# A change to a kernel

A Trainium2 kernel in Tile. Each change is traced through the code before it is run; then its result is given, and at the end why.

## The kernel

This version passes the check below.

~~~python
from contextlib import ExitStack
import concourse.bass as bass
import concourse.tile as tile
from concourse import mybir
from concourse.masks import make_identity
from concourse._compat import with_exitstack
F32 = mybir.dt.float32
AF = mybir.ActivationFunctionType
ALU = mybir.AluOpType
AX = mybir.AxisListType
PSUM = bass.MemoryType.PSUM
P = 128
EPS = 1e-5
@with_exitstack
def kernel_body(
    ctx: ExitStack,
    tc: tile.TileContext,
    x: bass.AP,
    ctx_in: bass.AP,
    g_xattn: bass.AP,
    g_ffn: bass.AP,
    ln_gamma: bass.AP,
    ln_beta: bass.AP,
    w_q: bass.AP,
    w_kv: bass.AP,
    w_out: bass.AP,
    b_out: bass.AP,
    gate: bass.AP,
    gate_w: bass.AP,
    gate_b: bass.AP,
    expert_w: bass.AP,
    expert_b: bass.AP,
    out: bass.AP,
):
    nc = tc.nc
    B, S, D = x.shape
    SK = ctx_in.shape[1]
    INNER = w_q.shape[1]
    DH = 64
    H = INNER // DH
    NPAIR = H // 2
    NC = D // P
    NE = expert_w.shape[0]
    NG = gate_w.shape[0]
    KM = 64
    SL = 16
    KR = SK - KM
    assert 0 < KR < SL and NPAIR * P == INNER and NPAIR == 8
    MAIN = H * KM
    REST = H * SL
    COLS = MAIN + REST
    NKC = COLS // P
    ONE = MAIN + KR
    ONE_PAIR = 0
    TPB = S // P
    NT = B * TPB
    SCALE = DH ** -0.5
    xf = x.flatten_outer_dims().rearrange("(t p) d -> t p d", p=P)
    of = out.flatten_outer_dims().rearrange("(t p) d -> t p d", p=P)
    const = ctx.enter_context(tc.tile_pool(name="const", bufs=1))
    ps_s = ctx.enter_context(tc.tile_pool(name="ps_s", bufs=1, space=PSUM))
    ps_t = ctx.enter_context(tc.tile_pool(name="ps_t", bufs=2, space=PSUM))
    ps_m = ctx.enter_context(tc.tile_pool(name="ps_m", bufs=3, space=PSUM))
    def tr_tile(name):
        return ps_t.tile([P, 4, P], F32, tag="tr", name=name)
    def mm_tile(name):
        return ps_m.tile([P, 512], F32, tag="mm", name=name)
    ident = const.tile([P, P], F32, name="ident")
    make_identity(nc, ident)
    eps_t = const.tile([P, 1], F32, name="eps_t")
    nc.gpsimd.memset(eps_t, EPS)
    revidx = const.tile([P, NG], F32, name="revidx")
    for e in range(NG):
        nc.gpsimd.memset(revidx[:, e : e + 1], float(NG - e))
    onehot = const.tile([P, 2 * SL], F32, name="onehot")
    nc.gpsimd.memset(onehot, 0.0)
    nc.gpsimd.memset(onehot[0:1, KR : KR + 1], 1.0)
    attn = const.tile([P, COLS], F32, name="attn")
    nc.gpsimd.memset(attn[:, MAIN:], 0.0)
    nc.gpsimd.memset(attn[:, ONE : ONE + 1], 1.0)
    blk = const.tile([P, NPAIR, P + 2 * SL], F32, name="blk")
    nc.gpsimd.memset(blk, 0.0)
    gam = const.tile([P, NC], F32, name="gam")
    bet = const.tile([P, NC], F32, name="bet")
    gates = const.tile([P, 3], F32, name="gates")
    gbias = const.tile([P, NG], F32, name="gbias")
    bout = const.tile([P, D], F32, name="bout")
    nc.gpsimd.memset(bout, 0.0)
    ebias = const.tile([NE, D], F32, name="ebias")
    gwT = const.tile([P, NC, NG], F32, name="gwT")
    nc.gpsimd.dma_start(gam, ln_gamma.rearrange("(c p) -> p c", p=P))
    nc.gpsimd.dma_start(bet, ln_beta.rearrange("(c p) -> p c", p=P))
    for n, g in enumerate((g_xattn, gate, g_ffn)):
        nc.gpsimd.dma_start(gates[:, n : n + 1], g.partition_broadcast(P))
    nc.gpsimd.dma_start(gbias, gate_b.partition_broadcast(P))
    nc.gpsimd.dma_start(bout[0:1, :], b_out.unsqueeze(0))
    nc.gpsimd.dma_start(ebias, expert_b)
    tg = const.tile([P, 3], F32, name="tg")
    nc.scalar.activation(tg, gates, AF.Tanh)
    gx = const.tile([P, 1], F32, name="gx")
    nc.vector.tensor_mul(gx, tg[:, 0:1], tg[:, 1:2])
    gf = tg[:, 2:3]
    kT = const.tile([P, NPAIR, B * SK], F32, name="kT")
    vT = const.tile([P, NPAIR, B * SK], F32, name="vT")
    wqT = const.tile([P, NPAIR, D], F32, name="wqT")
    wout = const.tile([P, NPAIR, D], F32, name="wout")
    we = [const.tile([P, NC, D], F32, name=f"we{e}") for e in range(NE)]
    m_sb = const.tile([P, NC, COLS], F32, name="m_sb")
    vw = const.tile([P, NKC, D], F32, name="vw")
    with tc.tile_pool(name="setup", bufs=1) as sp, tc.tile_pool(name="wstream", bufs=4) as wsp:
        cn = sp.tile([SK, B, D], F32, name="cn")
        nc.sync.dma_start(cn, ctx_in.rearrange("b k d -> k b d"))
        cT = sp.tile([P, NC, B * SK], F32, name="cT")
        for c in range(NC):
            ptr = tr_tile(f"ctr{c}")
            for b in range(B):
                nc.tensor.transpose(
                    ptr[:, b, :SK], cn[:, b, c * P : (c + 1) * P], ident[:SK, :SK]
                )
            nc.vector.tensor_copy(
                cT[:, c, :].rearrange("p (b k) -> p b k", b=B), ptr[:, :, :SK]
            )
        for s in range(INNER // P):
            w = wsp.tile([P, NC, 2 * P], F32, tag="ws", name=f"wkv{s}")
            nc.sync.dma_start(
                w, w_kv[:, s * 2 * P : (s + 1) * 2 * P].rearrange("(c p) n -> p c n", p=P)
            )
            for half in range(2):
                j = 2 * s + half
                pk = mm_tile(f"pkv{j}")
                for c in range(NC):
                    nc.tensor.matmul(
                        pk[:, : B * SK],
                        w[:, c, half * P : (half + 1) * P],
                        cT[:, c, :],
                        start=(c == 0),
                        stop=(c == NC - 1),
                    )
                dst = kT[:, j, :] if j < NPAIR else vT[:, j - NPAIR, :]
                if half:
                    nc.vector.tensor_copy(dst, pk[:, : B * SK])
                else:
                    nc.scalar.copy(dst, pk[:, : B * SK])
        for c in range(NC):
            w = wsp.tile([P, INNER], F32, tag="ws", name=f"wq{c}")
            nc.sync.dma_start(w, w_q[c * P : (c + 1) * P, :])
            for g in range(NPAIR // 4):
                ptr = tr_tile(f"qtr{c}_{g}")
                for jj in range(4):
                    j = 4 * g + jj
                    nc.tensor.transpose(ptr[:, jj, :], w[:, j * P : (j + 1) * P], ident)
                nc.vector.tensor_copy(
                    wqT[:, 4 * g : 4 * g + 4, c * P : (c + 1) * P], ptr
                )
        nc.sync.dma_start(wout, w_out.rearrange("(j p) n -> p j n", p=P))
        gwn = sp.tile([NG, D], F32, name="gwn")
        nc.gpsimd.dma_start(gwn, gate_w)
        ptr = tr_tile("gtr")
        for c in range(NC):
            nc.tensor.transpose(
                ptr[:, c, :NG], gwn[:, c * P : (c + 1) * P], ident[:NG, :NG]
            )
        nc.vector.tensor_copy(gwT, ptr[:, :, :NG])
    work = ctx.enter_context(tc.tile_pool(name="work", bufs=2))
    small = ctx.enter_context(tc.tile_pool(name="small", bufs=3))
    def fill_blk(b, src):
        k0 = b * SK
        for hh in range(2):
            r = slice(hh * DH, (hh + 1) * DH)
            nc.gpsimd.tensor_copy(
                blk[r, :, hh * KM : (hh + 1) * KM], src[r, :, k0 : k0 + KM]
            )
            nc.gpsimd.tensor_copy(
                blk[r, :, P + hh * SL : P + hh * SL + KR], src[r, :, k0 + KM : k0 + SK]
            )
    def build_m(b):
        fill_blk(b, kT)
        for c in range(NC):
            cs = slice(c * P, (c + 1) * P)
            for q in range(2):
                pm = mm_tile(f"pm{b}_{c}_{q}")
                for jj in range(4):
                    j = 4 * q + jj
                    nc.tensor.matmul(
                        pm[:, jj * P : (jj + 1) * P],
                        wqT[:, j, cs],
                        blk[:, j, :P],
                        start=True,
                        stop=True,
                    )
                nc.scalar.copy(m_sb[:, c, q * 512 : (q + 1) * 512], pm)
            pm = mm_tile(f"pm{b}_{c}_r")
            for j in range(NPAIR):
                nc.tensor.matmul(
                    pm[:, j * 2 * SL : (j + 1) * 2 * SL],
                    wqT[:, j, cs],
                    blk[:, j, P:],
                    start=True,
                    stop=True,
                )
            nc.scalar.copy(m_sb[:, c, MAIN:], pm[:, :REST])
    def build_vw(b):
        fill_blk(b, vT)
        for j in range(NPAIR):
            pv = mm_tile(f"pv{b}_{j}")
            nc.tensor.matmul(pv, blk[:, j, :P], wout[:, j, :], start=True, stop=True)
            nc.scalar.copy(vw[:, j, :], pv)
        for q in range(2):
            pv = mm_tile(f"pvr{b}_{q}")
            for jj in range(4):
                j = 4 * q + jj
                with_bias = j == ONE_PAIR
                rows = pv[jj * 2 * SL : (jj + 1) * 2 * SL, :]
                nc.tensor.matmul(
                    rows, blk[:, j, P:], wout[:, j, :], start=True, stop=not with_bias
                )
                if with_bias:
                    nc.tensor.matmul(rows, onehot, bout, start=False, stop=True)
            nc.scalar.copy(vw[:, NPAIR + q, :], pv)
    def layernorm(dst, src, name):
        st = small.tile([P, 6], F32, tag="st", name=f"st_{name}")
        nc.vector.bn_stats(st, src)
        mv = small.tile([P, 2], F32, tag="mv", name=f"mv_{name}")
        nc.vector.bn_aggr(mv, st)
        sd = small.tile([P, 1], F32, tag="sd", name=f"sd_{name}")
        nc.scalar.activation(sd, mv[:, 1:2], AF.Sqrt, bias=eps_t)
        rs = small.tile([P, 1], F32, tag="rs", name=f"rs_{name}")
        nc.vector.reciprocal(rs, sd)
        nc.vector.tensor_scalar(dst, src, mv[:, 0:1], rs, ALU.subtract, ALU.mult)
    xs, xnTs, x1s, hTs, cws = {}, {}, {}, {}, {}
    def load_x(i):
        xt = work.tile([P, D], F32, tag="x", name=f"x_{i}", bufs=3)
        nc.sync.dma_start(xt, xf[i])
        xs[i] = xt
    def prep(i):
        y = work.tile([P, D], F32, tag="y", name=f"y_{i}", bufs=1)
        layernorm(y, xs[i], f"a{i}")
        layernorm(y, y, f"b{i}")
        ptr = tr_tile(f"xtr{i}")
        for c in range(NC):
            nc.tensor.transpose(ptr[:, c, :], y[:, c * P : (c + 1) * P], ident)
        xnT = work.tile([P, NC, P], F32, tag="xnT", name=f"xnT_{i}", bufs=1)
        for c in range(NC):
            nc.scalar.activation(
                xnT[:, c, :],
                ptr[:, c, :],
                AF.Identity,
                bias=bet[:, c : c + 1],
                scale=gam[:, c : c + 1],
            )
        xnTs[i] = xnT
    def heads(t, n0, n1, width):
        return t[:, n0:n1].rearrange("p (h k) -> p h k", k=width)
    def scores_softmax(i):
        xnT = xnTs.pop(i)
        sc = ps_s.tile([P, COLS], F32, tag="sc", name=f"sc_{i}")
        for n0 in range(0, COLS, 512):
            n1 = min(n0 + 512, COLS)
            for c in range(NC):
                nc.tensor.matmul(
                    sc[:, n0:n1],
                    xnT[:, c, :],
                    m_sb[:, c, n0:n1],
                    start=(c == 0),
                    stop=(c == NC - 1),
                )
        s_main, a_main = heads(sc, 0, MAIN, KM), heads(attn, 0, MAIN, KM)
        s_rest = heads(sc, MAIN, COLS, SL)[:, :, :KR]
        a_rest = heads(attn, MAIN, COLS, SL)[:, :, :KR]
        mx = small.tile([P, H], F32, tag="mx", name=f"mx_{i}")
        mr = small.tile([P, H], F32, tag="mr", name=f"mr_{i}")
        nc.vector.tensor_reduce(mx, s_main, AX.X, ALU.max)
        nc.vector.tensor_reduce(mr, s_rest, AX.X, ALU.max)
        nc.vector.tensor_tensor(mx, mx, mr, ALU.max)
        for a, s, w in ((a_main, s_main, KM), (a_rest, s_rest, KR)):
            nc.vector.tensor_tensor(
                a, s, mx.unsqueeze(2).to_broadcast([P, H, w]), ALU.subtract
            )
            nc.scalar.activation(a, a, AF.Exp, scale=SCALE)
        sm = small.tile([P, H], F32, tag="sm", name=f"sm_{i}")
        sr = small.tile([P, H], F32, tag="sr", name=f"sr_{i}")
        nc.vector.tensor_reduce(sm, a_main, AX.X, ALU.add)
        nc.vector.tensor_reduce(sr, a_rest, AX.X, ALU.add)
        nc.vector.tensor_tensor(sm, sm, sr, ALU.add)
        ri = small.tile([P, H], F32, tag="ri", name=f"ri_{i}")
        nc.vector.reciprocal(ri, sm)
        for a, w in ((a_main, KM), (a_rest, KR)):
            nc.vector.tensor_tensor(
                a, a, ri.unsqueeze(2).to_broadcast([P, H, w]), ALU.mult
            )
    def attend(i):
        aTs = []
        for k0 in range(0, NKC, 4):
            n = min(4, NKC - k0)
            ptr = tr_tile(f"atr{i}_{k0}")
            for k in range(n):
                nc.tensor.transpose(
                    ptr[:, k, :], attn[:, (k0 + k) * P : (k0 + k + 1) * P], ident
                )
            aT = work.tile([P, 4, P], F32, tag="aT", name=f"aT_{i}_{k0}", bufs=3)
            nc.scalar.copy(aT[:, :n, :], ptr[:, :n, :])
            aTs.append(aT)
        po = mm_tile(f"po{i}")
        for k in range(NKC):
            nc.tensor.matmul(
                po, aTs[k // 4][:, k % 4, :], vw[:, k, :], start=(k == 0), stop=(k == NKC - 1)
            )
        x1 = work.tile([P, D], F32, tag="x1", name=f"x1_{i}", bufs=3)
        nc.vector.scalar_tensor_tensor(x1, po, gx, xs.pop(i), ALU.mult, ALU.add)
        x1s[i] = x1
    def norm_h(i):
        h = work.tile([P, D], F32, tag="h", name=f"h_{i}", bufs=1)
        layernorm(h, x1s[i], f"h{i}")
        ptr = tr_tile(f"htr{i}")
        for c in range(NC):
            nc.tensor.transpose(ptr[:, c, :], h[:, c * P : (c + 1) * P], ident)
        hT = work.tile([P, NC, P], F32, tag="hT", name=f"hT_{i}")
        nc.scalar.copy(hT, ptr)
        hTs[i] = hT
    def route(i):
        hT = hTs[i]
        pg = mm_tile(f"pg{i}")
        for c in range(NC):
            nc.tensor.matmul(
                pg[:, :NG], hT[:, c, :], gwT[:, c, :], start=(c == 0), stop=(c == NC - 1)
            )
        def t10(tag):
            return small.tile([P, NG], F32, tag=tag, name=f"{tag}_{i}")
        def t1(tag):
            return small.tile([P, 1], F32, tag=tag, name=f"{tag}_{i}")
        lg, p, c1, c2, s1, p2 = (t10(t) for t in ("lg", "p", "c1", "c2", "s1", "p2"))
        nm, se, rse, m1, b1, m2, b2, dn, dz, rd = (
            t1(t) for t in ("nm", "se", "rse", "m1", "b1", "m2", "b2", "dn", "dz", "rd")
        )
        nc.vector.tensor_tensor(lg, pg[:, :NG], gbias, ALU.add)
        nc.vector.tensor_reduce(nm, lg, AX.X, ALU.max, negate=True)
        nc.scalar.activation(p, lg, AF.Exp, bias=nm)
        nc.vector.tensor_reduce(se, p, AX.X, ALU.add)
        nc.vector.reciprocal(rse, se)
        nc.vector.tensor_scalar(p, p, rse, None, ALU.mult)
        nc.vector.tensor_reduce(m1, p, AX.X, ALU.max)
        nc.vector.scalar_tensor_tensor(c1, p, m1, revidx, ALU.is_equal, ALU.mult)
        nc.vector.tensor_reduce(b1, c1, AX.X, ALU.max)
        nc.vector.tensor_scalar(s1, c1, b1, None, ALU.is_equal)
        nc.vector.scalar_tensor_tensor(p2, s1, -2.0, p, ALU.mult, ALU.add)
        nc.vector.tensor_reduce(m2, p2, AX.X, ALU.max)
        nc.vector.scalar_tensor_tensor(c2, p2, m2, revidx, ALU.is_equal, ALU.mult)
        nc.vector.tensor_reduce(b2, c2, AX.X, ALU.max)
        nc.vector.scalar_tensor_tensor(s1, c2, b2, s1, ALU.is_equal, ALU.add)
        cw = small.tile([P, NE], F32, tag="cw", name=f"cw_{i}")
        nc.vector.tensor_tensor(cw, s1[:, :NE], p[:, :NE], ALU.mult)
        nc.vector.tensor_reduce(dn, cw, AX.X, ALU.add)
        nc.vector.tensor_scalar(dz, dn, 0.0, None, ALU.is_le)
        nc.vector.tensor_tensor(dn, dn, dz, ALU.add)
        nc.vector.reciprocal(rd, dn)
        nc.vector.tensor_scalar(cw, cw, rd, gf, ALU.mult, ALU.mult)
        cws[i] = cw
    def expert_bias(i):
        ptr = tr_tile(f"wtr{i}")
        nc.tensor.transpose(ptr[:NE, 0, :], cws[i], ident)
        cwT = small.tile([NE, P], F32, tag="cwT", name=f"cwT_{i}")
        nc.scalar.copy(cwT, ptr[:NE, 0, :])
        pb = mm_tile(f"pb{i}")
        nc.tensor.matmul(pb, cwT, ebias, start=True, stop=True)
        nc.vector.tensor_tensor(x1s[i], pb, x1s[i], ALU.add)
    def experts(i, es):
        for e in es:
            pe = mm_tile(f"pe{i}_{e}")
            for c in range(NC):
                nc.tensor.matmul(
                    pe, hTs[i][:, c, :], we[e][:, c, :], start=(c == 0), stop=(c == NC - 1)
                )
            nc.vector.scalar_tensor_tensor(
                x1s[i], pe, cws[i][:, e : e + 1], x1s[i], ALU.mult, ALU.add
            )
    load_x(0)
    load_x(1)
    for e in range(NE):
        nc.scalar.dma_start(we[e], expert_w[e].rearrange("(c p) n -> p c n", p=P))
    prep(0)
    build_m(0)
    build_vw(0)
    for i in range(NT + 1):
        last = i % TPB == TPB - 1 and i < NT - 1
        if i + 2 < NT:
            load_x(i + 2)
        if i < NT:
            scores_softmax(i)
            if last:
                build_m(i // TPB + 1)
        if i > 0:
            expert_bias(i - 1)
            experts(i - 1, range(NE // 2))
        if i < NT:
            attend(i)
            if last:
                build_vw(i // TPB + 1)
        if i + 1 < NT:
            prep(i + 1)
        if i < NT:
            norm_h(i)
        if i > 0:
            experts(i - 1, range(NE // 2, NE))
            nc.sync.dma_start(of[i - 1], x1s.pop(i - 1))
            hTs.pop(i - 1), cws.pop(i - 1)
        if i < NT:
            route(i)
_INS = [
    'x', 'ctx_1024', 'g_xattn', 'g_ffn', 'L0_xattn_ln_gamma', 'L0_xattn_ln_beta',
    'L0_xattn_w_q', 'L0_xattn_w_kv', 'L0_xattn_w_out', 'L0_xattn_b_out', 'L0_xattn_gate',
    'L0_ffn_gate_w', 'L0_ffn_gate_b', 'L0_ffn_expert_w', 'L0_ffn_expert_b',
]
_OUTS = [((4, 2048, 512), 'float32')]
def kernel(**inputs):
    import numpy as _np
    import concourse.bacc as _bacc
    import concourse.tile as _tile
    from concourse import mybir as _mybir
    from concourse.bass_utils import run_bass_kernel_spmd as _run
    nc = _bacc.Bacc("TRN2", target_bir_lowering=False, num_devices=1)
    arrays, args = {}, []
    for name in _INS:
        a = _np.ascontiguousarray(inputs[name])
        arrays[f"in_{name}_dram"] = a
        args.append(nc.dram_tensor(f"in_{name}_dram", a.shape, _mybir.dt.from_np(a.dtype), kind="ExternalInput").ap())
    for i, (shape, dtype) in enumerate(_OUTS):
        dt = _mybir.dt.from_np(_np.dtype(dtype))
        args.append(nc.dram_tensor(f"out_{i}_dram", shape, dt, kind="ExternalOutput").ap())
    with _tile.TileContext(nc) as tc:
        kernel_body(tc, *args)
    r = _run(nc, [arrays], core_ids=[0])
    got = tuple(r.results[0][f"out_{i}_dram"] for i in range(len(_OUTS)))
    return got[0]
~~~

## The check

Each version is built for the chip and then run in the instruction-level simulator with its race detector on. The run must end, and the outputs must be finite and agree with the reference within bounds. A version can fail by a data race, a semaphore race, a deadlock, NaN or inf, wrong values, a read of memory that it has not written, or a refusal by the build. The simulator fills memory that was never written with NaN and refuses most reads of bytes that still belong to an earlier tile. Tile gives a tile its slot at its first write; tiles of one tag take their slots in the order in which the code first writes them, while other ready work may be reordered; a deadlock over slots is found when the kernel is built.

## Change 1, to the kernel above

~~~diff
--- before.py
+++ after.py
@@ -5,10 +5,14 @@
 from concourse.masks import make_identity
 from concourse._compat import with_exitstack
 F32 = mybir.dt.float32
+BF16 = mybir.dt.bfloat16
+I32 = mybir.dt.int32
+U32 = mybir.dt.uint32
 AF = mybir.ActivationFunctionType
 ALU = mybir.AluOpType
 AX = mybir.AxisListType
 PSUM = bass.MemoryType.PSUM
+ENG = mybir.EngineType
 P = 128
 EPS = 1e-5
 @with_exitstack
@@ -42,25 +46,31 @@
     NC = D // P
     NE = expert_w.shape[0]
     NG = gate_w.shape[0]
-    KM = 64
-    SL = 16
-    KR = SK - KM
-    assert 0 < KR < SL and NPAIR * P == INNER and NPAIR == 8
-    MAIN = H * KM
-    REST = H * SL
-    COLS = MAIN + REST
-    NKC = COLS // P
-    ONE = MAIN + KR
-    ONE_PAIR = 0
+    assert NPAIR * P == INNER and NPAIR == 8
+    W2 = 2 * SK
+    COLS = H * SK
+    NKC = -(-(COLS + 1) // P)
+    KLAST = COLS + 1 - (NKC - 1) * P
+    PADC = NKC * P
     TPB = S // P
     NT = B * TPB
+    T = NT * P
     SCALE = DH ** -0.5
+    ROW = 528
+    NRB = 6
+    CAP = T
+    NROWS = NE * CAP
+    BIG = 4 * NROWS
+    NS = NT + NE
+    GAP = W2 + P
     xf = x.flatten_outer_dims().rearrange("(t p) d -> t p d", p=P)
-    of = out.flatten_outer_dims().rearrange("(t p) d -> t p d", p=P)
+    of = out.flatten_outer_dims()
+    oft = of.rearrange("(t p) d -> t p d", p=P)
     const = ctx.enter_context(tc.tile_pool(name="const", bufs=1))
     ps_s = ctx.enter_context(tc.tile_pool(name="ps_s", bufs=1, space=PSUM))
     ps_t = ctx.enter_context(tc.tile_pool(name="ps_t", bufs=2, space=PSUM))
     ps_m = ctx.enter_context(tc.tile_pool(name="ps_m", bufs=3, space=PSUM))
+    hb = [tc.dram_tile([NROWS + 1, ROW], I32, name=f"hb{k}") for k in range(2)]
     def tr_tile(name):
         return ps_t.tile([P, 4, P], F32, tag="tr", name=name)
     def mm_tile(name):
@@ -69,24 +79,51 @@
     make_identity(nc, ident)
     eps_t = const.tile([P, 1], F32, name="eps_t")
     nc.gpsimd.memset(eps_t, EPS)
-    revidx = const.tile([P, NG], F32, name="revidx")
-    for e in range(NG):
-        nc.gpsimd.memset(revidx[:, e : e + 1], float(NG - e))
-    onehot = const.tile([P, 2 * SL], F32, name="onehot")
+    ones_b = const.tile([P, P], BF16, name="ones_b")
+    nc.gpsimd.memset(ones_b, 1.0)
+    upper = const.tile([P, P], BF16, name="upper")
+    nc.gpsimd.memset(upper, 1.0)
+    nc.gpsimd.affine_select(
+        upper, upper, pattern=[[1, P]], compare_op=ALU.is_gt, fill=0.0,
+        base=0, channel_multiplier=-1,
+    )
+    iota_e = const.tile([P, NG], F32, name="iota_e")
+    nc.gpsimd.iota(iota_e, [[1, NG]], base=0, channel_multiplier=0, allow_small_or_imprecise_dtypes=True)
+    rowoff = const.tile([P, 2, NG], F32, name="rowoff")
+    nc.gpsimd.memset(rowoff, float(BIG))
+    for k in range(2):
+        for e in range(NE):
+            nc.gpsimd.memset(rowoff[:, k, e : e + 1], float(e * CAP))
+    tokid = const.tile([P, NT], I32, name="tokid")
+    nc.gpsimd.iota(tokid, [[P, NT]], base=0, channel_multiplier=1)
+    onehot = const.tile([P, P], F32, name="onehot")
     nc.gpsimd.memset(onehot, 0.0)
-    nc.gpsimd.memset(onehot[0:1, KR : KR + 1], 1.0)
-    attn = const.tile([P, COLS], F32, name="attn")
-    nc.gpsimd.memset(attn[:, MAIN:], 0.0)
-    nc.gpsimd.memset(attn[:, ONE : ONE + 1], 1.0)
-    blk = const.tile([P, NPAIR, P + 2 * SL], F32, name="blk")
-    nc.gpsimd.memset(blk, 0.0)
+    nc.gpsimd.memset(onehot[0:1, KLAST - 1 : KLAST], 1.0)
+    attns = []
+    for n in range(2):
+        a = const.tile([P, COLS + 1], F32, name=f"attn{n}")
+        nc.gpsimd.memset(a[:, COLS:], 1.0)
+        attns.append(a)
+    rows = []
+    for n in range(NRB):
+        r = const.tile([P, ROW], F32, name=f"row{n}")
+        nc.gpsimd.memset(r[:, D:], 0.0)
+        rows.append(r)
+    nc.gpsimd.memset(rows[0][0:1, :D], 0.0)
+    nc.gpsimd.memset(rows[0][0:1, D + 2 : D + 3].bitcast(I32), BIG)
+    for k in range(2):
+        nc.gpsimd.dma_start(hb[k][NROWS : NROWS + 1, :], rows[0][0:1, :].bitcast(I32))
+    blks = []
+    for n in range(2):
+        b = const.tile([P, NPAIR * GAP + P], F32, name=f"blk{n}")
+        nc.gpsimd.memset(b, 0.0)
+        blks.append(b)
     gam = const.tile([P, NC], F32, name="gam")
     bet = const.tile([P, NC], F32, name="bet")
     gates = const.tile([P, 3], F32, name="gates")
     gbias = const.tile([P, NG], F32, name="gbias")
     bout = const.tile([P, D], F32, name="bout")
     nc.gpsimd.memset(bout, 0.0)
-    ebias = const.tile([NE, D], F32, name="ebias")
     gwT = const.tile([P, NC, NG], F32, name="gwT")
     nc.gpsimd.dma_start(gam, ln_gamma.rearrange("(c p) -> p c", p=P))
     nc.gpsimd.dma_start(bet, ln_beta.rearrange("(c p) -> p c", p=P))
@@ -94,17 +131,23 @@
         nc.gpsimd.dma_start(gates[:, n : n + 1], g.partition_broadcast(P))
     nc.gpsimd.dma_start(gbias, gate_b.partition_broadcast(P))
     nc.gpsimd.dma_start(bout[0:1, :], b_out.unsqueeze(0))
-    nc.gpsimd.dma_start(ebias, expert_b)
     tg = const.tile([P, 3], F32, name="tg")
     nc.scalar.activation(tg, gates, AF.Tanh)
     gx = const.tile([P, 1], F32, name="gx")
     nc.vector.tensor_mul(gx, tg[:, 0:1], tg[:, 1:2])
     gf = tg[:, 2:3]
-    kT = const.tile([P, NPAIR, B * SK], F32, name="kT")
-    vT = const.tile([P, NPAIR, B * SK], F32, name="vT")
-    wqT = const.tile([P, NPAIR, D], F32, name="wqT")
-    wout = const.tile([P, NPAIR, D], F32, name="wout")
-    we = [const.tile([P, NC, D], F32, name=f"we{e}") for e in range(NE)]
+    big = const.tile([P, NE * NC * D], F32, name="big")
+    we = big.rearrange("p (e c d) -> p e c d", e=NE, c=NC)
+    o = 0
+    wqT = big[:, o : o + NPAIR * D].rearrange("p (j d) -> p j d", j=NPAIR)
+    o += NPAIR * D
+    wout = big[:, o : o + NPAIR * D].rearrange("p (j d) -> p j d", j=NPAIR)
+    o += NPAIR * D
+    kT = big[:, o : o + NPAIR * B * SK].rearrange("p (j k) -> p j k", j=NPAIR)
+    o += NPAIR * B * SK
+    vT = big[:, o : o + NPAIR * B * SK].rearrange("p (j k) -> p j k", j=NPAIR)
+    o += NPAIR * B * SK
+    assert o <= NE * NC * D
     m_sb = const.tile([P, NC, COLS], F32, name="m_sb")
     vw = const.tile([P, NKC, D], F32, name="vw")
     with tc.tile_pool(name="setup", bufs=1) as sp, tc.tile_pool(name="wstream", bufs=4) as wsp:
@@ -163,60 +206,47 @@
         nc.vector.tensor_copy(gwT, ptr[:, :, :NG])
     work = ctx.enter_context(tc.tile_pool(name="work", bufs=2))
     small = ctx.enter_context(tc.tile_pool(name="small", bufs=3))
-    def fill_blk(b, src):
-        k0 = b * SK
+    def fill_blk(blk, b, src):
+        v = blk[:, : NPAIR * GAP].rearrange("p (j g) -> p j g", j=NPAIR)
         for hh in range(2):
             r = slice(hh * DH, (hh + 1) * DH)
             nc.gpsimd.tensor_copy(
-                blk[r, :, hh * KM : (hh + 1) * KM], src[r, :, k0 : k0 + KM]
-            )
-            nc.gpsimd.tensor_copy(
-                blk[r, :, P + hh * SL : P + hh * SL + KR], src[r, :, k0 + KM : k0 + SK]
+                v[r, :, P + hh * SK : P + (hh + 1) * SK], src[r, :, b * SK : (b + 1) * SK]
             )
     def build_m(b):
-        fill_blk(b, kT)
-        for c in range(NC):
-            cs = slice(c * P, (c + 1) * P)
-            for q in range(2):
-                pm = mm_tile(f"pm{b}_{c}_{q}")
-                for jj in range(4):
-                    j = 4 * q + jj
+        blk = blks[0]
+        fill_blk(blk, b, kT)
+        for j0, j1 in ((0, 3), (3, 6), (6, 8)):
+            for c in range(NC):
+                pm = mm_tile(f"pm{b}_{c}_{j0}")
+                for j in range(j0, j1):
                     nc.tensor.matmul(
-                        pm[:, jj * P : (jj + 1) * P],
-                        wqT[:, j, cs],
-                        blk[:, j, :P],
+                        pm[:, (j - j0) * W2 : (j - j0 + 1) * W2],
+                        wqT[:, j, c * P : (c + 1) * P],
+                        blk[:, j * GAP + P : (j + 1) * GAP],
                         start=True,
                         stop=True,
                     )
-                nc.scalar.copy(m_sb[:, c, q * 512 : (q + 1) * 512], pm)
-            pm = mm_tile(f"pm{b}_{c}_r")
-            for j in range(NPAIR):
+                nc.scalar.copy(m_sb[:, c, j0 * W2 : j1 * W2], pm[:, : (j1 - j0) * W2])
+    def build_vw(b):
+        blk = blks[1]
+        fill_blk(blk, b, vT)
+        for k in range(NKC):
+            js = [j for j in range(NPAIR) if j * W2 < (k + 1) * P and (j + 1) * W2 > k * P]
+            last = k == NKC - 1
+            pv = mm_tile(f"pv{b}_{k}")
+            for n, j in enumerate(js):
+                a = j * GAP + P + k * P - j * W2
                 nc.tensor.matmul(
-                    pm[:, j * 2 * SL : (j + 1) * 2 * SL],
-                    wqT[:, j, cs],
-                    blk[:, j, P:],
-                    start=True,
-                    stop=True,
+                    pv,
+                    blk[:, a : a + P],
+                    wout[:, j, :],
+                    start=(n == 0),
+                    stop=(n == len(js) - 1 and not last),
                 )
-            nc.scalar.copy(m_sb[:, c, MAIN:], pm[:, :REST])
-    def build_vw(b):
-        fill_blk(b, vT)
-        for j in range(NPAIR):
-            pv = mm_tile(f"pv{b}_{j}")
-            nc.tensor.matmul(pv, blk[:, j, :P], wout[:, j, :], start=True, stop=True)
-            nc.scalar.copy(vw[:, j, :], pv)
-        for q in range(2):
-            pv = mm_tile(f"pvr{b}_{q}")
-            for jj in range(4):
-                j = 4 * q + jj
-                with_bias = j == ONE_PAIR
-                rows = pv[jj * 2 * SL : (jj + 1) * 2 * SL, :]
-                nc.tensor.matmul(
-                    rows, blk[:, j, P:], wout[:, j, :], start=True, stop=not with_bias
-                )
-                if with_bias:
-                    nc.tensor.matmul(rows, onehot, bout, start=False, stop=True)
-            nc.scalar.copy(vw[:, NPAIR + q, :], pv)
+            if last:
+                nc.tensor.matmul(pv, onehot, bout, start=False, stop=True)
+            nc.scalar.copy(vw[:, k, :], pv)
     def layernorm(dst, src, name):
         st = small.tile([P, 6], F32, tag="st", name=f"st_{name}")
         nc.vector.bn_stats(st, src)
@@ -227,19 +257,19 @@
         rs = small.tile([P, 1], F32, tag="rs", name=f"rs_{name}")
         nc.vector.reciprocal(rs, sd)
         nc.vector.tensor_scalar(dst, src, mv[:, 0:1], rs, ALU.subtract, ALU.mult)
-    xs, xnTs, x1s, hTs, cws = {}, {}, {}, {}, {}
+    xs, xnTs, x1s, hrs, masks = {}, {}, {}, {}, {}
     def load_x(i):
-        xt = work.tile([P, D], F32, tag="x", name=f"x_{i}", bufs=3)
+        xt = work.tile([P, D], F32, tag="x", name=f"x_{i}", bufs=4)
         nc.sync.dma_start(xt, xf[i])
         xs[i] = xt
     def prep(i):
-        y = work.tile([P, D], F32, tag="y", name=f"y_{i}", bufs=1)
+        y = work.tile([P, D], F32, tag="y", name=f"y_{i}", bufs=2)
         layernorm(y, xs[i], f"a{i}")
         layernorm(y, y, f"b{i}")
         ptr = tr_tile(f"xtr{i}")
         for c in range(NC):
             nc.tensor.transpose(ptr[:, c, :], y[:, c * P : (c + 1) * P], ident)
-        xnT = work.tile([P, NC, P], F32, tag="xnT", name=f"xnT_{i}", bufs=1)
+        xnT = work.tile([P, NC, P], F32, tag="xnT", name=f"xnT_{i}", bufs=2)
         for c in range(NC):
             nc.scalar.activation(
                 xnT[:, c, :],
@@ -249,8 +279,8 @@
                 scale=gam[:, c : c + 1],
             )
         xnTs[i] = xnT
-    def heads(t, n0, n1, width):
-        return t[:, n0:n1].rearrange("p (h k) -> p h k", k=width)
+    def heads(t):
+        return t[:, :COLS].rearrange("p (h k) -> p h k", k=SK)
     def scores_softmax(i):
         xnT = xnTs.pop(i)
         sc = ps_s.tile([P, COLS], F32, tag="sc", name=f"sc_{i}")
@@ -264,147 +294,310 @@
                     start=(c == 0),
                     stop=(c == NC - 1),
                 )
-        s_main, a_main = heads(sc, 0, MAIN, KM), heads(attn, 0, MAIN, KM)
-        s_rest = heads(sc, MAIN, COLS, SL)[:, :, :KR]
-        a_rest = heads(attn, MAIN, COLS, SL)[:, :, :KR]
+        attn = attns[i % 2]
+        s, a = heads(sc), heads(attn)
         mx = small.tile([P, H], F32, tag="mx", name=f"mx_{i}")
-        mr = small.tile([P, H], F32, tag="mr", name=f"mr_{i}")
-        nc.vector.tensor_reduce(mx, s_main, AX.X, ALU.max)
-        nc.vector.tensor_reduce(mr, s_rest, AX.X, ALU.max)
-        nc.vector.tensor_tensor(mx, mx, mr, ALU.max)
-        for a, s, w in ((a_main, s_main, KM), (a_rest, s_rest, KR)):
-            nc.vector.tensor_tensor(
-                a, s, mx.unsqueeze(2).to_broadcast([P, H, w]), ALU.subtract
-            )
-            nc.scalar.activation(a, a, AF.Exp, scale=SCALE)
+        nc.vector.tensor_reduce(mx, s, AX.X, ALU.max)
+        nc.vector.tensor_tensor(
+            a, s, mx.unsqueeze(2).to_broadcast([P, H, SK]), ALU.subtract
+        )
+        nc.scalar.activation(attn[:, :COLS], attn[:, :COLS], AF.Exp, scale=SCALE)
         sm = small.tile([P, H], F32, tag="sm", name=f"sm_{i}")
-        sr = small.tile([P, H], F32, tag="sr", name=f"sr_{i}")
-        nc.vector.tensor_reduce(sm, a_main, AX.X, ALU.add)
-        nc.vector.tensor_reduce(sr, a_rest, AX.X, ALU.add)
-        nc.vector.tensor_tensor(sm, sm, sr, ALU.add)
+        nc.vector.tensor_reduce(sm, a, AX.X, ALU.add)
         ri = small.tile([P, H], F32, tag="ri", name=f"ri_{i}")
         nc.vector.reciprocal(ri, sm)
-        for a, w in ((a_main, KM), (a_rest, KR)):
-            nc.vector.tensor_tensor(
-                a, a, ri.unsqueeze(2).to_broadcast([P, H, w]), ALU.mult
-            )
+        nc.vector.tensor_tensor(
+            a, a, ri.unsqueeze(2).to_broadcast([P, H, SK]), ALU.mult
+        )
     def attend(i):
+        attn = attns[i % 2]
         aTs = []
         for k0 in range(0, NKC, 4):
             n = min(4, NKC - k0)
             ptr = tr_tile(f"atr{i}_{k0}")
-            for k in range(n):
-                nc.tensor.transpose(
-                    ptr[:, k, :], attn[:, (k0 + k) * P : (k0 + k + 1) * P], ident
-                )
             aT = work.tile([P, 4, P], F32, tag="aT", name=f"aT_{i}_{k0}", bufs=3)
-            nc.scalar.copy(aT[:, :n, :], ptr[:, :n, :])
+            for k in range(k0, k0 + n):
+                m = KLAST if k == NKC - 1 else P
+                nc.tensor.transpose(ptr[:m, k - k0, :], attn[:, k * P : k * P + m], ident)
+            full = n if k0 + n < NKC else n - 1
+            nc.scalar.copy(aT[:, :full, :], ptr[:, :full, :])
+            if full < n:
+                nc.scalar.copy(aT[:KLAST, full, :], ptr[:KLAST, full, :])
             aTs.append(aT)
         po = mm_tile(f"po{i}")
         for k in range(NKC):
+            m = KLAST if k == NKC - 1 else P
             nc.tensor.matmul(
-                po, aTs[k // 4][:, k % 4, :], vw[:, k, :], start=(k == 0), stop=(k == NKC - 1)
+                po, aTs[k // 4][:m, k % 4, :], vw[:m, k, :], start=(k == 0), stop=(k == NKC - 1)
             )
         x1 = work.tile([P, D], F32, tag="x1", name=f"x1_{i}", bufs=3)
         nc.vector.scalar_tensor_tensor(x1, po, gx, xs.pop(i), ALU.mult, ALU.add)
-        x1s[i] = x1
-    def norm_h(i):
-        h = work.tile([P, D], F32, tag="h", name=f"h_{i}", bufs=1)
-        layernorm(h, x1s[i], f"h{i}")
+        st = nc.scalar.dma_start(oft[i], x1)
+        hr = rows[i % NRB]
+        layernorm(hr[:, :D], x1, f"h{i}")
+        hrs[i] = hr
+    def gate_logits(i):
+        hr = hrs[i]
         ptr = tr_tile(f"htr{i}")
         for c in range(NC):
-            nc.tensor.transpose(ptr[:, c, :], h[:, c * P : (c + 1) * P], ident)
-        hT = work.tile([P, NC, P], F32, tag="hT", name=f"hT_{i}")
+            nc.tensor.transpose(ptr[:, c, :], hr[:, c * P : (c + 1) * P], ident)
+        hT = work.tile([P, NC, P], F32, tag="hT", name=f"hT_{i}", bufs=3)
         nc.scalar.copy(hT, ptr)
-        hTs[i] = hT
-    def route(i):
-        hT = hTs[i]
         pg = mm_tile(f"pg{i}")
         for c in range(NC):
             nc.tensor.matmul(
                 pg[:, :NG], hT[:, c, :], gwT[:, c, :], start=(c == 0), stop=(c == NC - 1)
             )
-        def t10(tag):
-            return small.tile([P, NG], F32, tag=tag, name=f"{tag}_{i}")
-        def t1(tag):
-            return small.tile([P, 1], F32, tag=tag, name=f"{tag}_{i}")
-        lg, p, c1, c2, s1, p2 = (t10(t) for t in ("lg", "p", "c1", "c2", "s1", "p2"))
-        nm, se, rse, m1, b1, m2, b2, dn, dz, rd = (
-            t1(t) for t in ("nm", "se", "rse", "m1", "b1", "m2", "b2", "dn", "dz", "rd")
-        )
+        return pg
+    csum = [small.tile([P, 2, NG], BF16, tag="cs", name="cs_init")]
+    nc.vector.memset(csum[0], 0.0)
+    scatters = []
+    def choose(i, pg):
+        def t1(tag, n=1, dt=F32):
+            return small.tile([P, n], dt, tag=tag, name=f"{tag}_{i}")
+        lg, p, v8, w2, wk = t1("lg", NG), t1("p", NG), t1("v8", 8), t1("w2", 2), t1("wk", 2)
+        i8 = t1("i8", 8, U32)
+        nm, se, rse, dn, rd = (t1(t) for t in ("nm", "se", "rse", "dn", "rd"))
         nc.vector.tensor_tensor(lg, pg[:, :NG], gbias, ALU.add)
         nc.vector.tensor_reduce(nm, lg, AX.X, ALU.max, negate=True)
         nc.scalar.activation(p, lg, AF.Exp, bias=nm)
         nc.vector.tensor_reduce(se, p, AX.X, ALU.add)
         nc.vector.reciprocal(rse, se)
         nc.vector.tensor_scalar(p, p, rse, None, ALU.mult)
-        nc.vector.tensor_reduce(m1, p, AX.X, ALU.max)
-        nc.vector.scalar_tensor_tensor(c1, p, m1, revidx, ALU.is_equal, ALU.mult)
-        nc.vector.tensor_reduce(b1, c1, AX.X, ALU.max)
-        nc.vector.tensor_scalar(s1, c1, b1, None, ALU.is_equal)
-        nc.vector.scalar_tensor_tensor(p2, s1, -2.0, p, ALU.mult, ALU.add)
-        nc.vector.tensor_reduce(m2, p2, AX.X, ALU.max)
-        nc.vector.scalar_tensor_tensor(c2, p2, m2, revidx, ALU.is_equal, ALU.mult)
-        nc.vector.tensor_reduce(b2, c2, AX.X, ALU.max)
-        nc.vector.scalar_tensor_tensor(s1, c2, b2, s1, ALU.is_equal, ALU.add)
-        cw = small.tile([P, NE], F32, tag="cw", name=f"cw_{i}")
-        nc.vector.tensor_tensor(cw, s1[:, :NE], p[:, :NE], ALU.mult)
-        nc.vector.tensor_reduce(dn, cw, AX.X, ALU.add)
-        nc.vector.tensor_scalar(dz, dn, 0.0, None, ALU.is_le)
-        nc.vector.tensor_tensor(dn, dn, dz, ALU.add)
+        nc.vector.max(v8, p)
+        nc.vector.max_index(i8, v8, p)
+        idx = t1("idx", 2)
+        nc.vector.tensor_copy(idx, i8[:, 0:2])
+        msk = small.tile([P, 2, NG], BF16, tag="msk", name=f"msk_{i}")
+        nc.vector.tensor_tensor(
+            msk,
+            iota_e.unsqueeze(1).to_broadcast([P, 2, NG]),
+            idx.unsqueeze(2).to_broadcast([P, 2, NG]),
+            ALU.is_equal,
+        )
+        masks[i] = msk
+        nc.vector.scalar_tensor_tensor(
+            w2, idx, float(NE), v8[:, 0:2], ALU.is_lt, ALU.mult
+        )
+        nc.vector.tensor_reduce(dn, w2, AX.X, ALU.add)
+        nc.vector.scalar_tensor_tensor(dn, dn, 0.0, dn, ALU.is_le, ALU.add)
         nc.vector.reciprocal(rd, dn)
-        nc.vector.tensor_scalar(cw, cw, rd, gf, ALU.mult, ALU.mult)
-        cws[i] = cw
-    def expert_bias(i):
-        ptr = tr_tile(f"wtr{i}")
-        nc.tensor.transpose(ptr[:NE, 0, :], cws[i], ident)
-        cwT = small.tile([NE, P], F32, tag="cwT", name=f"cwT_{i}")
-        nc.scalar.copy(cwT, ptr[:NE, 0, :])
-        pb = mm_tile(f"pb{i}")
-        nc.tensor.matmul(pb, cwT, ebias, start=True, stop=True)
-        nc.vector.tensor_tensor(x1s[i], pb, x1s[i], ALU.add)
-    def experts(i, es):
-        for e in es:
-            pe = mm_tile(f"pe{i}_{e}")
-            for c in range(NC):
-                nc.tensor.matmul(
-                    pe, hTs[i][:, c, :], we[e][:, c, :], start=(c == 0), stop=(c == NC - 1)
-                )
-            nc.vector.scalar_tensor_tensor(
-                x1s[i], pe, cws[i][:, e : e + 1], x1s[i], ALU.mult, ALU.add
-            )
-    load_x(0)
-    load_x(1)
-    for e in range(NE):
-        nc.scalar.dma_start(we[e], expert_w[e].rearrange("(c p) n -> p c n", p=P))
+        hr = hrs[i]
+        nc.vector.tensor_scalar(hr[:, D : D + 2], w2, rd, gf, ALU.mult, ALU.mult)
+        nc.gpsimd.tensor_copy(hr[:, D + 2 : D + 3].bitcast(I32), tokid[:, i : i + 1])
+    def dispatch(i):
+        msk, hr = masks.pop(i), hrs.pop(i)
+        c0 = csum[0]
+        pp = mm_tile(f"pp{i}")
+        m2 = msk.rearrange("p k e -> p (k e)")
+        nc.tensor.matmul(pp[:, : 2 * NG], upper, m2, start=True, stop=False)
+        nc.tensor.matmul(
+            pp[:, : 2 * NG], ones_b, c0.rearrange("p k e -> p (k e)"), start=False, stop=True
+        )
+        c1 = small.tile([P, 2, NG], BF16, tag="cs", name=f"cs_{i}")
+        nc.vector.tensor_tensor(c1, c0, msk, ALU.add)
+        csum[0] = c1
+        pos = small.tile([P, 2, NG], F32, tag="pos", name=f"pos_{i}")
+        nc.vector.tensor_tensor(
+            pos, pp[:, : 2 * NG].rearrange("p (k e) -> p k e", k=2), rowoff, ALU.add
+        )
+        nc.vector.tensor_tensor(pos, pos, msk, ALU.mult)
+        dst = small.tile([P, 2], I32, tag="dst", name=f"dst_{i}")
+        with nc.allow_low_precision("row numbers are whole and below 2^24"):
+            nc.vector.tensor_reduce(dst, pos, AX.X, ALU.add)
+        for k in range(2):
+            ins = nc.gpsimd.indirect_dma_start(
+                out=hb[k],
+                out_offset=bass.IndirectOffsetOnAxis(ap=dst[:, k : k + 1], axis=0),
+                in_=hr[:, :].bitcast(I32),
+                in_offset=None,
+                bounds_check=NROWS - 1,
+                oob_is_err=False,
+            )
+            tc.declare_no_dep(ins.ins, group="scatter", reason="rows of one bucket differ")
+            tc.add_to_no_dep_group("scatter", ins.ins)
+    for i in range(3):
+        load_x(i)
     prep(0)
     build_m(0)
     build_vw(0)
+    scores_softmax(0)
+    prep(1)
     for i in range(NT + 1):
-        last = i % TPB == TPB - 1 and i < NT - 1
+        if i + 3 < NT:
+            load_x(i + 3)
+        if i + 1 < NT:
+            if (i + 1) % TPB == 0:
+                build_m((i + 1) // TPB)
+            scores_softmax(i + 1)
+        pg = gate_logits(i - 1) if i > 0 else None
         if i + 2 < NT:
-            load_x(i + 2)
-        if i < NT:
-            scores_softmax(i)
-            if last:
-                build_m(i // TPB + 1)
+            prep(i + 2)
         if i > 0:
-            expert_bias(i - 1)
-            experts(i - 1, range(NE // 2))
+            choose(i - 1, pg)
         if i < NT:
             attend(i)
-            if last:
-                build_vw(i // TPB + 1)
-        if i + 1 < NT:
-            prep(i + 1)
-        if i < NT:
-            norm_h(i)
+            if (i + 1) % TPB == 0 and i + 1 < NT:
+                build_vw((i + 1) // TPB)
         if i > 0:
-            experts(i - 1, range(NE // 2, NE))
-            nc.sync.dma_start(of[i - 1], x1s.pop(i - 1))
-            hTs.pop(i - 1), cws.pop(i - 1)
-        if i < NT:
-            route(i)
+            dispatch(i - 1)
+        if i == NT - TPB + 1:
+            for e in range(NE):
+                nc.sync.dma_start(we[:, e], expert_w[e].rearrange("(c p) n -> p c n", p=P))
+    pc = mm_tile("pc")
+    nc.tensor.matmul(
+        pc[:, : 2 * NG], ones_b, csum[0].rearrange("p k e -> p (k e)"), start=True, stop=True
+    )
+    ph = ctx.enter_context(tc.tile_pool(name="ph2", bufs=1))
+    eb = m_sb.rearrange("p c n -> p (c n)")[:, : NE * D].rearrange("p (e d) -> p e d", e=NE)
+    nc.sync.dma_start(eb, expert_b.partition_broadcast(P))
+    cnt = ph.tile([P, 2, NE], F32, name="cnt")
+    nc.vector.tensor_copy(
+        cnt, pc[:, : 2 * NG].rearrange("p (k e) -> p k e", k=2)[:, :, :NE]
+    )
+    it = ph.tile([P, NS], F32, name="it")
+    nc.gpsimd.iota(it, [[1, NS]], base=0, channel_multiplier=0, allow_small_or_imprecise_dtypes=True)
+    i128 = ph.tile([P, NT], F32, name="i128")
+    nc.gpsimd.iota(i128, [[P, NT]], base=0, channel_multiplier=0, allow_small_or_imprecise_dtypes=True)
+    iota_p = ph.tile([P, 1], F32, name="iota_p")
+    nc.gpsimd.iota(iota_p, [[0, 1]], base=0, channel_multiplier=1, allow_small_or_imprecise_dtypes=True)
+    cmp = ph.tile([P, NE, NT], F32, name="cmp")
+    nt = ph.tile([P, 2, NE], F32, name="nt")
+    send = ph.tile([P, 2, NE], F32, name="send")
+    for k in range(2):
+        nc.vector.tensor_tensor(
+            cmp,
+            cnt[:, k, :].unsqueeze(2).to_broadcast([P, NE, NT]),
+            i128.unsqueeze(1).to_broadcast([P, NE, NT]),
+            ALU.is_gt,
+        )
+        nc.vector.tensor_reduce(nt[:, k, :], cmp, AX.X, ALU.add)
+    nc.vector.tensor_copy(send, nt)
+    for e in range(1, NE):
+        nc.vector.tensor_tensor(
+            send[:, :, e : e + 1], send[:, :, e : e + 1], send[:, :, e - 1 : e], ALU.add
+        )
+    end = ph.tile([P, 2, NE + 1], F32, name="end")
+    nc.vector.memset(end[:, :, NE:], 0.0)
+    nc.vector.tensor_tensor(end[:, :, :NE], send, nt, ALU.subtract)
+    nc.vector.scalar_tensor_tensor(
+        end[:, :, :NE], end[:, :, :NE], float(P), cnt, ALU.mult, ALU.add
+    )
+    dend = ph.tile([P, 2, NE], F32, name="dend")
+    nc.vector.tensor_tensor(dend, end[:, :, 1:], end[:, :, :NE], ALU.subtract)
+    drow = ph.tile([P, 2, NE], F32, name="drow")
+    nc.vector.tensor_scalar(drow, nt, -float(P), float(CAP), ALU.mult, ALU.add)
+    idx2 = ph.tile([P, 2, NS], I32, name="idx2")
+    ei = ph.tile([P, 2, NS], I32, name="ei")
+    ge = ph.tile([P, NS, NE], F32, name="ge")
+    gm = ph.tile([P, NS, NE], F32, name="gm")
+    f1 = ph.tile([P, NS], F32, name="f1")
+    f2 = ph.tile([P, NS], F32, name="f2")
+    f3 = ph.tile([P, NS], F32, name="f3")
+    def per_tile(v):
+        return v.unsqueeze(1).to_broadcast([P, NS, NE])
+    for k in range(2):
+        nc.vector.tensor_tensor(
+            ge, it.unsqueeze(2).to_broadcast([P, NS, NE]), per_tile(send[:, k, :]), ALU.is_ge
+        )
+        nc.vector.tensor_reduce(f1, ge, AX.X, ALU.add)
+        nc.vector.tensor_scalar(ei[:, k, :], f1, float(NE - 1), None, ALU.min)
+        nc.vector.tensor_tensor(gm, ge, per_tile(drow[:, k, :]), ALU.mult)
+        nc.vector.tensor_reduce(f2, gm, AX.X, ALU.add)
+        nc.vector.scalar_tensor_tensor(f2, it, float(P), f2, ALU.mult, ALU.add)
+        nc.vector.tensor_scalar(f2, f2, iota_p, -float(NROWS), ALU.add, ALU.add)
+        nc.vector.tensor_tensor(gm, ge, per_tile(dend[:, k, :]), ALU.mult)
+        nc.vector.tensor_reduce(f3, gm, AX.X, ALU.add)
+        nc.vector.scalar_tensor_tensor(f3, it, -float(P), f3, ALU.mult, ALU.add)
+        nc.vector.tensor_scalar(f3, f3, end[:, k, 0:1], None, ALU.add)
+        nc.vector.scalar_tensor_tensor(f2, f3, iota_p, f2, ALU.is_gt, ALU.mult)
+        nc.vector.tensor_scalar(idx2[:, k, :], f2, float(NROWS), None, ALU.add)
+    slots = [(k, s) for k in range(2) for s in range(NS)]
+    hss, toks, accs, hsTs, prev = {}, {}, {}, {}, {"ga": [], "sa": []}
+    def slot_load(n):
+        k, s = slots[n]
+        hs = rows[n % NRB]
+        nc.gpsimd.indirect_dma_start(
+            out=hs[:, :].bitcast(I32),
+            out_offset=None,
+            in_=hb[k],
+            in_offset=bass.IndirectOffsetOnAxis(ap=idx2[:, k, s : s + 1], axis=0),
+            bounds_check=NROWS,
+            oob_is_err=True,
+        )
+        hss[n] = hs
+    def slot_acc(n):
+        k, s = slots[n]
+        tok = hss[n][:, D + 2 : D + 3].bitcast(I32)
+        toks[n] = tok
+        acc = work.tile([P, D], F32, tag="x", name=f"acc_{n}", bufs=4)
+        ins = nc.gpsimd.indirect_dma_start(
+            out=acc,
+            out_offset=None,
+            in_=of,
+            in_offset=bass.IndirectOffsetOnAxis(ap=tok, axis=0),
+            bounds_check=T - 1,
+            oob_is_err=False,
+        )
+        tc.declare_no_dep(ins.ins, group=f"sc{k}", reason="tokens of one pass differ")
+        tc.add_to_no_dep_group(f"ga{k}", ins.ins)
+        accs[n] = acc
+    def slot_tr(n):
+        hs = hss[n]
+        ptr = tr_tile(f"str{n}")
+        for c in range(NC):
+            nc.tensor.transpose(ptr[:, c, :], hs[:, c * P : (c + 1) * P], ident)
+        hsT = work.tile([P, NC, P], F32, tag="hT", name=f"hsT_{n}", bufs=3)
+        nc.scalar.copy(hsT, ptr)
+        hsTs[n] = hsT
+    def slot_mm(n):
+        k, s = slots[n]
+        e = nc.values_load(
+            ei[0:1, k, s : s + 1],
+            engines=[ENG.PE, ENG.DVE],
+            min_val=0,
+            max_val=NE - 1,
+            skip_runtime_bounds_check_because="the table clamps it",
+        )
+        hsT = hsTs.pop(n)
+        pe = mm_tile(f"pe{n}")
+        for c in range(NC):
+            nc.tensor.matmul(
+                pe,
+                hsT[:, c, :],
+                we[:, bass.ds(e, 1), c, :].rearrange("p e d -> p (e d)"),
+                start=(c == 0),
+                stop=(c == NC - 1),
+            )
+        hs, acc, tok = hss.pop(n), accs.pop(n), toks.pop(n)
+        t = work.tile([P, D], F32, tag="y", name=f"yb_{n}", bufs=2)
+        nc.vector.tensor_tensor(
+            t, pe, eb[:, bass.ds(e, 1), :].rearrange("p e d -> p (e d)"), ALU.add
+        )
+        nc.vector.scalar_tensor_tensor(
+            acc, t, hs[:, D + k : D + k + 1], acc, ALU.mult, ALU.add
+        )
+        ins = nc.gpsimd.indirect_dma_start(
+            out=of,
+            out_offset=bass.IndirectOffsetOnAxis(ap=tok, axis=0),
+            in_=acc,
+            in_offset=None,
+            bounds_check=T - 1,
+            oob_is_err=False,
+        )
+        tc.declare_no_dep(ins.ins, group=f"sc{k}", reason="tokens of one pass differ")
+        tc.declare_no_dep(ins.ins, group=f"ga{k}", reason="tokens of one pass differ")
+        tc.add_to_no_dep_group(f"sc{k}", ins.ins)
+    N = len(slots)
+    for n in range(-5, N):
+        if 0 <= n + 5 < N:
+            slot_load(n + 5)
+        if 0 <= n + 2 < N:
+            slot_acc(n + 2)
+        if 0 <= n + 1 < N:
+            slot_tr(n + 1)
+        if n >= 0:
+            slot_mm(n)
 _INS = [
     'x', 'ctx_1024', 'g_xattn', 'g_ffn', 'L0_xattn_ln_gamma', 'L0_xattn_ln_beta',
     'L0_xattn_w_q', 'L0_xattn_w_kv', 'L0_xattn_w_out', 'L0_xattn_b_out', 'L0_xattn_gate',
~~~

### Trace

1. Diff hunks in order.
- Header: new dtypes and `ENG`.
- Constants: `KM/SL/KR` go; `W2`, `KLAST`, `ROW=528`, `CAP`, `NROWS`, `BIG`, `NS`, `GAP` come; two DRAM tiles `hb`.
- Setup: `upper`, `ones_b`, `rowoff`, `tokid`, two `attns`, six `rows`, two `blks`; row NROWS of each `hb` gets a dummy.
- `big` holds `wqT`, `wout`, `kT`, `vT` first, later `we`.
- `build_m` and `build_vw` use packed columns.
- Softmax and attend: packed, with a ragged last chunk.
- Routing: `max`/`max_index`, prefix counts, scatter into `hb`; x1 stored to `out` early.
- Phase 2: tables, gathers, a dynamic expert index, scatters to `out`.

2. Shapes. B=4, S=2048, D=512 give NT=64, T=8192, TPB=16. INNER=1024, H=16. The passing assert gives 64 < SK < 80. The values of SK, NE and NG are not printed; the trial values SK=77, NE=8, NG=10 are assumptions. Then W2=154, COLS=1232, NKC=10, KLAST=1233-1152=81. Does a group of three pairs fit a bank? 3*154=462, and 3*158=474 at worst, both below 512. `sc` has at most 1264 columns, still three banks; 3+2+3=8 banks.

3. `build_vw` windows. `a = j*GAP + P + k*P - j*W2`. For k=0, j=0, a=128, so columns 0..127 of pair 0. For k=1, js=[0,1]: j=0 gives a=256, 26 live columns then zeros of the next gap; j=1 gives a=282+128+128-154=384, 26 zeros then pair 1, which starts at 410. For k=9, js=[7]: a=1974+128+1152-1078=2176, ending 2304, within 2384. Column 80 of that window is column 1232, where `onehot` has its 1. `start=(n == 0)` leads each group and the bias matmul closes the last one. At SK=72 the last chunk would have no `js` and no start; that size is not shown to be in use. For 77 this closes.

4. Ragged attend. k=9 uses m=81: `ptr[:81,1,:]`, then `aT[:KLAST, full, :]` with full=1, and the matmul reads `[:m]` of both operands. No unwritten row of `aT` is read. Column COLS of both `attns` is memset to 1.0 and every later write stops at COLS.

5. Pipeline. At i=0, `load_x(3)`, scores 1 into `attns[1]`, prep 2, attend 0 from `attns[0]`. `load_x(i+3)` with bufs=4 needs the slot of x_{i-1}, popped by `attend(i-1)`. At i=47: `build_m(3)` follows scores 47, and `build_vw(3)` follows attend 47. `xnT` and `y` with two slots hold i+1 and i+2. `pg` is taken before `po`, and `choose` reads it before `attend`, so three `mm` slots suffice.

6. Does `we` overwrite `wqT` too early? The loads are issued at i=64-16+1=49, after the last builds at i=47, and go through the same tile `big`, so Tile records write-after-read edges. The size assert: 8192+64*77=13120 <= 16384. `eb` takes 4096 of 4928 words of `m_sb`, after all scores.

7. SBUF. In KiB: big 64, m_sb 19.3, vw 20, blks 18.6, rows 12.4, attns 9.6, bout 2 and small constants about 3: about 149. Work is x 8, y 4, xnT 4, aT 6, x1 6, hT 6 = 34; small about 3; ph about 13. About 199 against the 208 that the Trainium skill's SBUF page gives as usable. The setup phase is 149+31. By the same sum the passing kernel stood near 203, so this one is no larger under the trial values.

8. Prefix counts. `upper` keeps 1 where j-p>0, so `upper.T @ m2` counts earlier partitions; `ones_b` with `csum` adds earlier tiles. `csum` is bf16 with entries at most 64, exact. `cs` has three slots and a chain of two. `dst` sums one masked entry per k: position + e*8192, or BIG+position for an index >= NE. That exceeds `bounds_check=NROWS - 1` and is skipped. 262144*2112 bytes is below 2^31. Values stay under 2^24, so fp32 arithmetic is exact as the Vector page requires. The integer reduction is wrapped in `allow_low_precision`.

9. Weights. `w2=(idx<NE)*v8`; dn+(dn<=0) protects the reciprocal; `rd*gf` matches the old `cw`. The row number goes through a GpSimd copy of an int at most 8191, exact. Distinct destinations per scatter: (expert, position) is unique within k, which meets the DMA page's demand of unique indices.

10. Tables. `nt` counts i128 < cnt, i.e. ceil(cnt/128). The tile total is at most (8192+8*127)/128 < 72 = NS. For expert e, f2 = 128(s-start)+e*CAP+p-NROWS and f3 = 128*start+cnt-128s; `f3 > p` selects valid rows. After the last tile `end[NE]=0` makes f3 negative and the index NROWS. `ei` is clamped to NE-1. Only written `hb` rows or the dummy are gathered, and the dummy has finite zeros and token BIG.

11. Row ring in phase 2. `slot_load(n+5)` writes rows[(n-1)%6] after `slot_mm(n-1)` was traced; the scatter of n-1 reads its token from that buffer, an ordinary write-after-read edge. `acc` has four slots and lead 2.

12. Order on `out`. Pass 0 gathers and scatters touch different tokens except the same slot, ordered through `acc`. Pass 1 gathers are exempt only from `sc1`, so edges to `sc0` scatters stay. The DMA page says one queue does not order dependent DMAs, hence those edges must be real waits; the groups printed do not remove them. Whether the tracker keeps every member of an exempt group is not shown by the printed lines. The `oft[i]` stores are outside every group, so the exemptions leave their edges to the gathers.

13. Skipped rows of `acc`. In a partly filled tile, tok=BIG and `bounds_check=T - 1` with `oob_is_err=False` leaves those partitions unwritten, yet the next `scalar_tensor_tensor` reads all 128. Does that read find NaN? The slot belongs to tag "x", whose four slots were filled by x tiles, so the bytes are finite unless poisoned at reuse. The result is weight 0 plus stale data and is dropped by the scatter's own bound. It could still be refused as bytes of an earlier tile if ownership is kept per byte actually moved; the tile as a whole is written by the gather. This stays open.

14. Operand legality. GpSimd touches only SBUF; the Vector add has one PSUM input (`pe`) and one SBUF; `pg` and `pp` likewise. PE and DVE both load `e`. The bf16 matmuls pair bf16 with bf16. `max` over NG=10 values supplies eight.

15. Weighing. The arithmetic, rings and spaces close. The riskiest access is the read of `acc` rows skipped by the gather (G), then lost edges between exempt scatters and pass 1 gathers (B). Neither is shown by the printed lines: the skipped rows hold finite x data and are discarded by `bounds_check=T - 1` on the scatter. A pass is forecast, with these two as the reserve.

Verdict before the run: it passes the check (chance of passing: 66 in 100).

### Result

The version passed the check. It also gave the right result on a Trainium2 chip.

## Why change 1 passed

A near version read memory that it had not written, or went out of bounds:

~~~text
RuntimeError: Attempt to read data for sbuf tensor hr_0_628 (id: 89) accessed memory that's potentially conflicting with
  - wq1_296 (line 178, id: 40)
~~~

From that version to this one (the hunks that bear on the fault; 6 others are left out):

~~~diff
--- before.py
+++ after.py
@@ -57,5 +57,6 @@
     T = NT * P
     SCALE = DH ** -0.5
-    ROW = 520
+    ROW = 528
+    NRB = 6
     CAP = T
     NROWS = NE * CAP
@@ -104,4 +105,13 @@
         nc.gpsimd.memset(a[:, COLS:], 1.0)
         attns.append(a)
+    rows = []
+    for n in range(NRB):
+        r = const.tile([P, ROW], F32, name=f"row{n}")
+        nc.gpsimd.memset(r[:, D:], 0.0)
+        rows.append(r)
+    nc.gpsimd.memset(rows[0][0:1, :D], 0.0)
+    nc.gpsimd.memset(rows[0][0:1, D + 2 : D + 3].bitcast(I32), BIG)
+    for k in range(2):
+        nc.gpsimd.dma_start(hb[k][NROWS : NROWS + 1, :], rows[0][0:1, :].bitcast(I32))
     blks = []
     for n in range(2):
@@ -324,5 +334,5 @@
         nc.vector.scalar_tensor_tensor(x1, po, gx, xs.pop(i), ALU.mult, ALU.add)
         st = nc.scalar.dma_start(oft[i], x1)
-        hr = work.tile([P, ROW], F32, tag="hr", name=f"hr_{i}", bufs=4)
+        hr = rows[i % NRB]
         layernorm(hr[:, :D], x1, f"h{i}")
         hrs[i] = hr
@@ -400,5 +410,5 @@
                 out=hb[k],
                 out_offset=bass.IndirectOffsetOnAxis(ap=dst[:, k : k + 1], axis=0),
-                in_=hr[:, :],
+                in_=hr[:, :].bitcast(I32),
                 in_offset=None,
                 bounds_check=NROWS - 1,
~~~

The easiest place to break is the scatter in `dispatch`, which sends the full row with `in_=hr[:, :].bitcast(I32)`. The routing phase writes only part of it: `layernorm(hr[:, :D], ...)` fills columns 0 to 511, `hr[:, D : D + 2]` takes the two weights, and `hr[:, D + 2 : D + 3]` takes the token number. That makes 515 of `ROW = 528` columns, so 13 have no writer there. They are written by `nc.gpsimd.memset(r[:, D:], 0.0)` on each of the six persistent `rows`. No later line leaves them unwritten, and `hr = rows[i % NRB]` reuses those same buffers.

The near version took `hr` from the `work` pool with `ROW = 520` and had no such memset. Columns 515 to 519 were therefore unwritten, five in all. The pool lies over space that the closed setup pools had used, and the message names `hr_0` against `wq1`, a `wstream` tile. The message does not name the reading instruction. It is likely the scatter, the printed read that covers the tail.

The deciding rule comes from the stated check and the message: the simulator refuses most reads of bytes that still belong to an earlier tile. In phase 2 each gather refills a whole row, either a scattered one or the dummy row, which is also written in full.

The trace in hindsight. No single step decided it. The pass rested on the sums of steps 2 to 11, and the real risk was missed. Step 9 checks the weights and the token number but not the 13 columns behind them. Step 10's "Only written hb rows or the dummy are gathered" is true, but whether each row was written across its full width was never traced. Step 15 ranks the `acc` rows as the riskiest access and omits the row tail.

Step 7's ph "about 13" KiB is too high: with its trial sizes the tiles come to about 10 KiB, and the conclusion stands. The sums of steps 2, 3, 4, 6, 7, 8 and 10 rest on assumed values of SK, NE or NG.

The run settles steps 12 and 13 for the simulator: no race was reported and the skipped `acc` rows were not refused. The right result on the chip is a separate observation and does not prove that the exempted orderings are safe on every schedule.

To carry over. When a change moves whole padded records by DMA, count the columns written before the first full-row read. Check that a line clears the rest in that same buffer, above all where a pool reuses the space of closed pools.
